# A change to a kernel

A Trainium2 kernel in raw Bass. Each change is traced through the code before it is run; then its result is given, and at the end why.

## The inputs

The reference program's inputs, by name, type and shape:

~~~text
x: float32 [1354, 256]
adj: float32 [1354, 1354]
L0_gnn_Wq: float32 [256, 256]
L0_gnn_bq: float32 [256]
L0_gnn_Wk: float32 [256, 256]
L0_gnn_bk: float32 [256]
L0_gnn_Wv: float32 [256, 256]
L0_gnn_bv: float32 [256]
L1_gnn_W_sa: float32 [256, 256]
L1_gnn_a_sa: float32 [1, 512]
L1_gnn_W_gcnb: float32 [256, 256]
L1_gnn_b_gcnb: float32 [256]
L1_gnn_Wa: float32 [1, 512]
L1_gnn_ba: float32 [1]
L1_gnn_Wb: float32 [1, 512]
L1_gnn_bb: float32 [1]
L2_gnn_W: float32 [256, 256]
L2_gnn_b: float32 [256]
L3_gnn_W: float32 [256, 256]
L3_gnn_U: float32 [256, 256]
~~~

## The kernel

This version passes the check below. Parts that the changes do not touch are left out, as marked.

~~~python
from contextlib import ExitStack
import concourse.bass as bass
from concourse import mybir
ALU = mybir.AluOpType
ACT = mybir.ActivationFunctionType
AX_X = mybir.AxisListType.X
F32 = mybir.dt.float32
F32R = mybir.dt.float32r
BF16 = mybir.dt.bfloat16
P = 128
N = 1354
D = 256
C = D // P
NB = -(-N // P)
# ... lines 15 to 17 left out
BANK = 512
PER = BANK // P
NG = -(-NB // PER)
NT = NG * NB
# ... lines 22 to 27 stand in the diff
TINY = 2.0 ** -60
HALF_SCALE = 0.5 * D ** -0.5
def rows(b):
    return LAST if b == NB - 1 else P
# ... lines 32 to 35 left out
class Banks:
    def __init__(self, scores, shifts, moved, values, sums):
        self.scores, self.shifts, self.moved, self.values, self.sums = scores, shifts, moved, values, sums
B0 = Banks([0, 1], [2, 3], [3, 7], [6, 5], [4, 5, 6, 7])
B3 = Banks([4, 5], [6, 7], [6, 7], [1, 2], [0, 1, 2, 3])
TURNED = [[2, 4] * 5 + [2], [3, 7] * 4 + [3, 3, 3], [7, 3] * 4 + [7, 6, 7], [3, 4] * 4 + [3, 0, 3]]
XB_BANKS, XA_BANKS = [4, 5, 6, 7], [0, 1, 2, 3]
P2_BANKS = [4, 5]
G2_BANKS = [[0, 1, 2, 3], [4, 5, 6, 7], [0, 1, 2]]
ITEMS = ([("g", b) for b in range(8)] + [("h", b) for b in range(4)] + [("left", 0)] + [("h", b) for b in range(4, 8)]
         + [("left", 1)] + [("g", b) for b in range(8, NB)] + [("h", b) for b in range(8, NB)] + [("left", 2)])
def graph_layers_kernel(nc, x, adjT, wq, wk, wvT, wsa, wgcn, w2, w3, w3T, u3T, asa, cols, rws, eye, out):
    with ExitStack() as ctx:
        def sb(name, shape, dt=F32, home=ctx):
            return home.enter_context(nc.sbuf_tensor(name, shape, dt))
        def sem(name):
            return ctx.enter_context(nc.semaphore(name))
        def sems(name, n):
            return [sem(f"{name}{k}") for k in range(n)]
        def f(ap):
            return ap.bitcast(F32)
        x_sb = sb("x_sb", [P, NB, D])
# ... lines 58 to 64 stand in the diff
            v3 = sb("v3", [P, NB, D], F32, late)
            w_ring = sb("w_ring", [P, RING, BANK], F32, late)
            total = sb("total", [P, 2, BANK], F32, late)
# ... lines 68 to 77 stand in the diff
        gram = sb("gram", [P, C, D])
        rows_sb = sb("rows_sb", [P, 3 * D + 2])
# ... lines 80 to 97 left out
        ez = sb("ez", [P, NB, 2])
        ral = sb("ral", [P, NB, 2])
# ... lines 100 to 106 stand in the diff
        g = [t[:, :].rearrange("p (b w) -> p b w", w=W) for t in (big_hi, big_lo)]
        tT = [t[:, 0:C * N].rearrange("p (c n) -> p c n", c=C) for t in (mid_hi, mid_lo)]
        hb = [t[:, :].rearrange("p (b c n) -> p b c n", c=C, n=P) for t in (mid_hi, mid_lo)]
        at = [t[:, 0:RING * BANK].rearrange("p (r n) -> p r n", r=RING) for t in (mid_hi, mid_lo)]
        def staged(k):
            return s_sb[:, k, :].rearrange("p (c n) -> p c n", c=C)
        w3T_sb, u3T_sb, uw, wq_sb, wk_sb = (staged(k) for k in (8, 9, 10, 11, 12))
        bq_rep = s_sb[:, 14, 0:C * P].rearrange("p (c n) -> p c n", c=C)
        left = s_sb[:, 0:3, :]
        t2 = s_sb[:, 3:7, :].rearrange("p (u h) (b d) -> p u (h b) d", u=2, d=D)
        vb = m_sb[:, :, :].rearrange("p u (h d) -> p (u h) d", d=D)
        bv_row, b2_row, bg_row, bab = rows_sb[:, 0:D], rows_sb[:, D:2 * D], rows_sb[:, 2 * D:3 * D], rows_sb[:, 3 * D:]
# ... lines 119 to 124 stand in the diff
            return t[0:rows(n % NB), n % RING, 0:CW[n // NB]]
        def adj_tile(n):
            gi, j = n // NB, n % NB
            return adjT_sb[0:rows(j), j, gi * BANK:gi * BANK + CW[gi]]
# ... lines 129 to 134 left out
        ps = ctx.enter_context(nc.psum_tensor("ps", [P, 8, BANK], F32))
# ... lines 136 to 139 left out
        cols_in, ident_in, w_in, wv_in, lw_in, row_in = (sem(n) for n in ("cols_in", "ident_in", "w_in", "wv_in", "lw_in",
                                                                          "row_in"))
        wsa_in, wg_in, w2_in, w3_in, asa_in = (sem(n) for n in ("wsa_in", "wg_in", "w2_in", "w3_in", "asa_in"))
        x_in, a_in = sems("x_in", NG), sems("a_in", 6)
        out_sent, pads_set, consts_set, prep_v = sem("out_sent"), sem("pads_set"), sem("consts_set"), sem("prep_v")
        gq_mm, rcol_mm, bcol_mm, uw_mm, gram_mm = (sem(n) for n in ("gq_mm", "rcol_mm", "bcol_mm", "uw_mm", "gram_mm"))
        rcol_set, bqk_set, uw_set, gram_set, wlr_set, wext_set = (
            sem(n) for n in ("rcol_set", "bqk_set", "uw_set", "gram_set", "wlr_set", "wext_set"))
        whi, wlo = sems("whi", 7), sems("wlo", 7)
        st, mv, veps, rstd, ln = (sem(n) for n in ("st", "mv", "veps", "rstd", "ln"))
        zd, zt, hhi, hlo = (sem(n) for n in ("zd", "zt", "hhi", "hlo"))
        x_add = sems("x_add", 4)
        t_mm, t_hi, t_lo = sems("t_mm", 2), sems("t_hi", 2), sems("t_lo", 2)
        v_mm, vhi, vlo = sems("v_mm", 2), sems("vhi", 2), sem("vlo")
# ... lines 154 to 163 stand in the diff
        ahi, alo, alo_odd, xb_mm, xa_mm = sem("ahi"), sem("alo"), sem("alo_odd"), sem("xb_mm"), sem("xa_mm")
        summed, masked, leaky_done, e_hi, e_f, e_lo = (
            sem(n) for n in ("summed", "masked", "leaky_done", "e_hi", "e_f", "e_lo"))
        zz_set, zz_max, t2_set, ez_set, al_set, ral_set, t2_scaled = (
            sem(n) for n in ("zz_set", "zz_max", "t2_set", "ez_set", "al_set", "ral_set", "t2_scaled"))
        rs_set, rsi_set, sal_set, joined, th_set = (sem(n) for n in ("rs_set", "rsi_set", "sal_set", "joined", "th_set"))
        p2_mm, biased, h2hi, h2lo, mask2, agg2 = (sem(n) for n in ("p2_mm", "biased", "h2hi", "h2lo", "mask2", "agg2"))
        eye_add, w_set, tot_add, tot_mm = sem("eye_add"), sem("w_set"), sem("tot_add"), sem("tot_mm")
        def wait(eng, s, value):
            if value > 0:
                eng.wait_ge(s, value)
# ... lines 175 to 180 left out
        def _(sp):
            def weight(dst, src, signal):
                sp.dma_start(dst, src.rearrange("(c p) n -> p c n", p=P)).then_inc(signal, 16)
# ... lines 184 to 186 left out
            def adj_part(gi, j0, j1, signal):
                at_ = slice(gi * BANK, gi * BANK + CW[gi])
                sp.dma_start(adjT_sb[:, j0:j1, at_], adjT[:, j0:j1, at_]).then_inc(signal, 16)
            sp.dma_start(cols_sb[:, :, :], cols).then_inc(cols_in, 16)
            x_part(0, 4, x_in[0])
# ... lines 192 to 212 stand in the diff
            sp.wait_ge(wlo[2], 1)
            weight(raw_a[:, :, 0:D], w2, w2_in)
            sp.wait_ge(wlo[3], 1)
            weight(raw_b[:, :, 0:D], w3, w3_in)
# ... lines 217 to 221 left out
        def _(pool):
# ... lines 223 to 226 left out
            def norm(layer, gi):
                b0, b1 = blocks(gi)[0], last_of(gi)
                pool.wait_ge(mv, NB * layer + b1)
                pool.tensor_scalar(mr_all[:, b0:b1, 1], mr_all[:, b0:b1, 1], EPS, None, ALU.add)
                pool.tensor_scalar(mr_all[:, b0:b1, 0], mr_all[:, b0:b1, 0], -1.0, None, ALU.mult).then_inc(veps, 1)
                pool.wait_ge(veps, NG * layer + gi + 1)
                pool.tensor_tensor(mr_all[:, b0:b1, 1], mr_all[:, b0:b1, 1], mhalf[:, 0:1].broadcast_to((P, b1 - b0)),
                                   ALU.pow).then_inc(rstd, 1)
# ... lines 235 to 245 stand in the diff
                                   ALU.add).then_inc(bv_add, 1)
            for gi in range(NG):
                norm(0, gi)
# ... lines 249 to 260 stand in the diff
                pool.tensor_scalar(right[:, b0:b1], sx[:, b0:b1, 0], TINY, None, ALU.mult).then_inc(right_set, 1)
                pool.tensor_tensor(ext[:, b0:b1, :], sx[:, b0:b1, 2:4], bab.unsqueeze(1).broadcast_to((P, b1 - b0, 2)),
                                   ALU.add).then_inc(right_set, 1)
            def adj_lo(n):
                pool.wait_ge(ahi, n + 1)
                wait(pool, xb_mm, n - 2)
                pool.tensor_tensor(ring(at[1], n), adj_tile(n), f(ring(at[0], n)), ALU.subtract).then_inc(alo_odd, 1)
            def plus_half(b):
                pool.wait_ge(zd, NB + b + 1)
                pool.tensor_scalar(x_sb[0:rows(b), b, :], x_sb[0:rows(b), b, :], 0.5, None, ALU.add).then_inc(half_add, 1)
# ... lines 271 to 293 left out
            def plus_eye(b):
                r, n = rows(b), (b // PER) * NB + b
                pool.wait_ge(mask2, n + 1)
                pool.tensor_tensor(adjT_sb[0:r, b, b * P:b * P + r], adjT_sb[0:r, b, b * P:b * P + r], ident[0:r, 0:r],
                                   ALU.add).then_inc(eye_add, 1)
# ... lines 299 to 305 left out
            norm(3, 0)
            for b in range(4, 8):
                plus_eye(b)
            norm(3, 1)
# ... lines 310 to 317 stand in the diff
                act.activation(dst, src, ACT.Copy, scale=scale).then_inc(whi[k], 1)
            def z(b, layer):
                act.wait_ge(ln, NG * layer + b // PER + 1)
                wait(act, zt, NB * layer + b - 3)
                act.activation(z_buf[:, b % 4, :], x_sb[:, b, :], ACT.Identity, bias=mr_all[:, b, 0:1],
                               scale=mr_all[:, b, 1:2]).then_inc(zd, 1)
            def h_hi(b, layer):
                act.wait_ge(zt, NB * layer + b + 1)
                if layer == 1 and b == 0:
                    act.wait_ge(s_mm[0], NT)
                if layer == 2 and b == 0:
                    act.wait_ge(xb_mm, NT)
                act.activation(h_block(b, layer)[0], turned(b, layer)[:, :, 0:rows(b)], ACT.Relu).then_inc(hhi, 1)
            def t_hi_part(gi, a):
                for m, bank in enumerate((B3 if a else B0).moved):
                    dst = tT[0][:, m, gi * BANK:gi * BANK + CW[gi]]
                    act.wait_ge(t_mm[a], 2 * gi + m + 1)
                    if a:
                        act.activation(dst, ps[:, bank, 0:CW[gi]], ACT.Copy, scale=TINY).then_inc(t_hi[a], 1)
                    else:
                        act.activation(dst, ps[:, bank, 0:CW[gi]], ACT.Identity, bias=bqk[:, m:m + 1]).then_inc(t_hi[a], 1)
            def values(b, a):
                bank = (B3 if a else B0).values[b % 2]
                act.wait_ge(v_mm[a], b + 1)
                dst = v3[0:rows(b), b, :] if a else v_hi[0:rows(b), b, 0:D]
                act.activation(dst, ps[0:rows(b), bank, 0:D], ACT.Copy).then_inc(vhi[a], 1)
            def exps(n):
                act.wait_ge(s_sub[0], n + 1)
# ... lines 346 to 361 stand in the diff
                act.activation(g[0][0:rows(b), b, :], ps[0:rows(b), bank, 0:W], ACT.Copy).then_inc(ghi, 1)
            def h1_hi(b):
                act.wait_ge(h_mm, b + 1)
                bank = ITEMS.index(("h", b)) % 3
                act.activation(sx[0:rows(b), b, :], ps[0:rows(b), bank, D:WA], ACT.Copy).then_inc(sx_set, 1)
                act.activation(v_hi[0:rows(b), b, 0:D], ps[0:rows(b), bank, 0:D], ACT.Copy).then_inc(h1hi, 1)
            def lay_left(gi):
                act.wait_ge(left_mm, gi + 1)
                bank = ITEMS.index(("left", gi)) % 3
# ... lines 371 to 402 stand in the diff
                    values(s + 2, 0)
                if s + 7 < NB:
                    z(s + 7, 0)
                if s == 6:
# ... lines 407 to 420 stand in the diff
                    act.wait_ge(t_mm[0], 2 * NG)
# ... lines 422 to 575 left out
            for s in range(NB):
# ... lines 577 to 589 left out
                if s == 10:
                    values(9, 1)
                    values(10, 1)
            def exp3(n):
                gi, j = n // NB, n % NB
# ... lines 595 to 605 stand in the diff
            def split_lo(k, dst, src, hi, scale=None):
                dve.wait_ge(whi[k], 1)
                if scale is None:
                    dve.tensor_tensor(dst, src, f(hi), ALU.subtract).then_inc(wlo[k], 1)
                else:
                    dve.scalar_tensor_tensor(out=dst, in0=src, scalar=scale, in1=f(hi), op0=ALU.mult,
                                             op1=ALU.subtract).then_inc(wlo[k], 1)
# ... lines 613 to 620 left out
            def h_lo(b, layer):
                hi, lo = h_block(b, layer)
                dve.wait_ge(hhi, NB * layer + b + 1)
                dve.scalar_tensor_tensor(out=lo, in0=turned(b, layer)[:, :, 0:rows(b)], scalar=0.0, in1=f(hi), op0=ALU.max,
                                         op1=ALU.subtract).then_inc(hlo, 1)
            def t_lo_part(gi, a):
                for m, bank in enumerate((B3 if a else B0).moved):
                    at_ = slice(gi * BANK, gi * BANK + CW[gi])
                    dve.wait_ge(t_hi[a], 2 * gi + m + 1)
                    if a:
                        dve.scalar_tensor_tensor(out=tT[1][:, m, at_], in0=ps[:, bank, 0:CW[gi]], scalar=TINY,
                                                 in1=f(tT[0][:, m, at_]), op0=ALU.mult, op1=ALU.subtract).then_inc(
                                                     t_lo[a], 1)
                    else:
                        dve.scalar_tensor_tensor(out=tT[1][:, m, at_], in0=ps[:, bank, 0:CW[gi]], scalar=bqk[:, m:m + 1],
                                                 in1=f(tT[0][:, m, at_]), op0=ALU.add, op1=ALU.subtract).then_inc(
                                                     t_lo[a], 1)
            def values_lo(b):
                r, bank = rows(b), B0.values[b % 2]
                dve.wait_ge(vhi[0], b + 1)
                dve.tensor_scalar(r_all[0:r, b:b + 1], ps[0:r, bank, D:D + 1], bqc[0:r, 0:1], None, ALU.add)
                dve.tensor_tensor(v_lo[0:r, b, 0:D], ps[0:r, bank, 0:D], f(v_hi[0:r, b, 0:D]), ALU.subtract).then_inc(vlo, 1)
            def add(n):
                gi, j = n // NB, n % NB
                dve.wait_ge(a_in[(0 if j < 3 else 1 if j < 6 else 2 if j < 9 else 3) if gi == 0 else 3 + gi], 16)
                dve.wait_ge(s_mm[0], n + 1)
                wait(dve, plo, n - SLOTS + 1)
                if n == 8:
                    dve.wait_ge(gram_mm, 1)
                if n == 11:
                    dve.wait_ge(bcol_mm, 1)
                dve.tensor_tensor(slot(n), ps[0:rows(j), B0.scores[n % 2], 0:CW[gi]], adj_tile(n),
                                  ALU.add).then_inc(s_add[0], 1)
            def top(gi, a, op):
# ... lines 655 to 660 left out
                if a == 0:
                    r = r_all[:, gi * PER:gi * PER + k]
                    dve.wait_ge(mx_red[0], gi + 1)
                    dve.tensor_tensor(mxr[:, gi % 2, 0:k], mxr[:, gi % 2, 0:k], r, ALU.add).then_inc(mx_sum, 1)
                    dve.wait_ge(mx_sum, gi + 1)
                    dve.tensor_tensor(mx[:, gi % 2, 0:k], mxr[:, gi % 2, 0:k], r, ALU.subtract).then_inc(mx_set[0], 1)
            def running(n, a, op):
                gi, j = n // NB, n % NB
# ... lines 669 to 693 stand in the diff
                for b in blocks(gi):
                    r, bank = rows(b), B0.sums[b % PER]
                    dve.reciprocal(rinv[0:r, b:b + 1], ps[0:r, bank, D:D + 1]).then_inc(rinv_set[0], 1)
                for b in blocks(gi):
                    r, bank = rows(b), B0.sums[b % PER]
                    dve.wait_ge(rinv_set[0], b + 1)
                    dve.scalar_tensor_tensor(out=x_sb[0:r, b, :], in0=ps[0:r, bank, 0:D], scalar=rinv[0:r, b:b + 1],
                                             in1=x_sb[0:r, b, :], op0=ALU.mult, op1=ALU.add).then_inc(x_add[0], 1)
            def g_lo(b):
                r, bank = rows(b), ITEMS.index(("g", b)) % 3
                dve.wait_ge(ghi, b + 1)
                dve.tensor_tensor(g[1][0:r, b, :], ps[0:r, bank, 0:W], f(g[0][0:r, b, :]), ALU.subtract).then_inc(glo, 1)
            def h1_lo(b):
                r, bank = rows(b), ITEMS.index(("h", b)) % 3
# ... lines 708 to 721 stand in the diff
            dve.wait_ge(cols_in, 16)
# ... lines 723 to 726 left out
            def first_stats(gi):
                dve.wait_ge(x_in[gi], 32 if gi == NG - 1 else 16)
                for b in blocks(gi):
                    stats(b, 0)
                for b in blocks(gi):
                    aggr(b, 0)
            first_stats(0)
# ... lines 734 to 770 stand in the diff
                        dve.tensor_tensor_reduce(z_junk, raw_a[:, c, 0:D], asa_sb[:, 1 - s, :], 1.0, 0.0, ALU.mult, ALU.add,
# ... lines 772 to 798 stand in the diff
                    split_lo(3, wb_lo[:, :, :], raw_b[:, :, :], wb_hi[:, :, :])
# ... lines 800 to 804 left out
                if 38 <= s < 42:
                    h_lo(s - 38, 1)
# ... lines 807 to 815 stand in the diff
                wait(dve, xb_mm, n - 2)
                dve.tensor_tensor(ring(at[1], n), adj_tile(n), f(ring(at[0], n)), ALU.subtract).then_inc(alo, 1)
            def mask(n):
                dve.wait_ge(summed, n + 1)
                dve.scalar_tensor_tensor(out=sum1(n), in0=adj_tile(n), scalar=0.0, in1=sum1(n), op0=ALU.is_equal,
                                         op1=ALU.add).then_inc(masked, 1)
# ... lines 822 to 825 left out
            def e_lo_part(n):
                dve.wait_ge(e_f, n + 1)
                wait(dve, xa_mm, n - 2)
# ... lines 829 to 991 left out
            def add3(n):
                gi, j = n // NB, n % NB
                dve.wait_ge(s_mm[1], n + 1)
# ... lines 995 to 1016 stand in the diff
                for b in blocks(gi):
                    r, bank = rows(b), B3.shifts[gi % 2]
                    dve.reciprocal(rinv[0:r, b:b + 1], ps[0:r, bank, b % PER:b % PER + 1]).then_inc(rinv_set[1], 1)
                for b in blocks(gi):
                    r, bank = rows(b), B3.sums[b % PER]
                    dve.wait_ge(rinv_set[1], b + 1)
                    dve.scalar_tensor_tensor(out=x_sb[0:r, b, :], in0=ps[0:r, bank, 0:D], scalar=rinv[0:r, b:b + 1],
                                             in1=x_sb[0:r, b, :], op0=ALU.mult, op1=ALU.add).then_inc(x_add[3], 1)
# ... lines 1025 to 1041 left out
            for s in range(NB, NT + LAG - 1):
                for gi in range(NG):
                    if s == NB * gi + 12:
                        top(gi, 1, ALU.min)
                    if gi < 2 and s == NB * gi + 26:
# ... lines 1047 to 1055 stand in the diff
        def _(pe):
            def turn(b, layer):
                pe.wait_ge(zd, NB * layer + b + 1)
                wait(pe, hlo, NB * layer + turned_before(b, layer) if turned_before(b, layer) else 0)
# ... lines 1060 to 1062 left out
            def weight_product(bank, lhsT, rhs):
                for m in range(C):
                    for c in range(C):
                        ins = pe.matmul(ps[:, bank, m * D:(m + 1) * D], lhsT[:, c, m * P:(m + 1) * P], rhs[:, c, :],
                                        start=(c == 0), stop=(c == C - 1))
                return ins
# ... lines 1069 to 1080 left out
            def values(b, a):
                layer = 3 if a else 0
                bank = (B3 if a else B0).values[b % 2]
                pe.wait_ge(hlo, NB * layer + b + 1)
                if a:
                    wait(pe, vhi[1], b - 1)
                else:
                    wait(pe, vlo, b - 1)
                n = D if a else W
                project(ps[0:rows(b), bank, 0:n], b, layer, (wb_hi, wb_lo), n).then_inc(v_mm[a], 1)
            def make_t(gi, a):
                layer = 3 if a else 0
                pe.wait_ge(hlo, NB * layer + last_of(gi))
                for m, bank in enumerate((B3 if a else B0).moved):
                    wait(pe, t_lo[a], 2 * (gi - 1) + m + 1)
                    at_ = slice(gi * BANK, gi * BANK + CW[gi])
                    for c in range(C):
                        ins = products(pe, ps[:, bank, 0:CW[gi]],
                                       (wa_hi[:, c, m * P:(m + 1) * P], wa_lo[:, c, m * P:(m + 1) * P]),
                                       (hT[0][:, c, at_], hT[1][:, c, at_]), c == 0, c == C - 1)
                    ins.then_inc(t_mm[a], 1)
            def score(n, a):
                gi, j = n // NB, n % NB
                banks, layer = (B3, 3) if a else (B0, 0)
                pe.wait_ge(t_lo[a], 2 * gi + 2)
                pe.wait_ge(hlo, NB * layer + (max(j + 1, 8) if a else j + 1))
                wait(pe, s_add[a], n - 1)
                at_, mine = slice(gi * BANK, gi * BANK + CW[gi]), slice(j * P, j * P + rows(j))
                for c in range(C):
                    ins = products(pe, ps[0:rows(j), banks.scores[n % 2], 0:CW[gi]],
                                   (hT[0][:, c, mine], hT[1][:, c, mine]), (tT[0][:, c, at_], tT[1][:, c, at_]),
                                   c == 0, c == C - 1)
                ins.then_inc(s_mm[a], 1)
            def turn_max(gi, a):
# ... lines 1115 to 1121 stand in the diff
                    k = b % PER
                    ins = pe.transpose(ps[:, bank, k * P:(k + 1) * P], m_sb[:, gi % 2, k * P:(k + 1) * P], ident[:, :])
                ins.then_inc(mt_mm[a], 1)
            def spread_max(gi, a):
# ... lines 1126 to 1131 left out
                ins.then_inc(mb_mm[a], 1)
            def weighted(n, banks, left_, right_, cols_, before_lo):
                gi, j = n // NB, n % NB
                k = rows(j)
                for b in blocks(gi):
                    mine = slice((b % PER) * P, (b % PER) * P + rows(b))
# ... lines 1138 to 1141 left out
                for b in blocks(gi):
                    mine = slice((b % PER) * P, (b % PER) * P + rows(b))
# ... lines 1144 to 1146 left out
            def aggregate0(n):
                gi = n // NB
                pe.wait_ge(phi, n + 1)
                if n == 0:
                    pe.wait_ge(hlo, NB)
                    pe.wait_ge(vlo, NB)
                    pe.wait_ge(t_lo[0], 2 * NG)
# ... lines 1154 to 1159 stand in the diff
            weight_column(6, wq_sb, bk_col).then_inc(rcol_mm, 1)
            pe.wait_ge(ident_in, 16)
# ... lines 1162 to 1166 left out
                ins = pe.matmul(ps[:, 5, C:C + 1], bq_rep[:, c, :], bk_col[:, c:c + 1],
                                start=(c == 0), stop=(c == C - 1))
# ... lines 1169 to 1196 stand in the diff
                    make_t(2, 0)
# ... lines 1198 to 1204 stand in the diff
                        pe.wait_ge(glo, b_ + 1)
                    elif kind_ == "h":
                        pe.wait_ge(h1lo, b_ + 1)
                        pe.wait_ge(sx_set, b_ + 1)
                    else:
                        pe.wait_ge(left_set, b_ + 1)
                return k % 3
            def project_g(b):
                pe.wait_ge(hlo, NB + b + 1)
                pe.wait_ge(wlo[3], 1)
                bank = item("g", b)
# ... lines 1216 to 1228 left out
            for s in range(NB, NT + LAG):
# ... lines 1230 to 1233 left out
                for gi in range(NG):
                    if s == NB * gi + 11:
                        turn_max(gi, 0)
# ... lines 1237 to 1243 stand in the diff
                if 38 <= s < 42:
# ... lines 1245 to 1262 left out
            def aggregate_a(n):
# ... lines 1264 to 1272 left out
                weighted(n, XA_BANKS, (p_hi, p_lo), (v_hi, v_lo), W, lambda: pe.wait_ge(e_lo, n + 1)).then_inc(xa_mm, 1)
# ... lines 1274 to 1284 left out
            lay_left(1)
            aggregate_b(0)
            aggregate_b(1)
            turn(8, 1)
            turn(9, 1)
            aggregate_b(2)
            project_g(8)
            turn(10, 1)
# ... lines 1293 to 1326 left out
            def aggregate2(n):
# ... lines 1328 to 1339 left out
                for b in blocks(gi):
                    mine = slice((b % PER) * P, (b % PER) * P + rows(b))
# ... lines 1342 to 1373 left out
            def aggregate3(n):
                gi, j = n // NB, n % NB
                k = rows(j)
                pe.wait_ge(w_set, n + 1)
# ... lines 1378 to 1380 left out
                if n % NB == 0:
                    wait(pe, x_add[3], last_of(gi - 1) if gi else 0)
                for b in blocks(gi):
                    mine = slice((b % PER) * P, (b % PER) * P + rows(b))
                    ins = pe.matmul(ps[0:rows(b), B3.sums[b % PER], 0:D], w_ring[0:k, n % RING, mine], v3[0:k, j, :],
                                    start=(j == 0), stop=(j == NB - 1))
# ... lines 1387 to 1393 stand in the diff
                                    total[:, gi % 2, k * P:k * P + rows(b)], ones[:, :], start=True, stop=True)
                ins.then_inc(tot_mm, 1)
            for s in range(NT + LAG):
# ... lines 1397 to 1455 left out
~~~

## The check

Each version is built for the chip and then run in the instruction-level simulator with its race detector on. The run must end, and the outputs must be finite and agree with the reference within bounds. A version can fail by a data race, a semaphore race, a deadlock, NaN or inf, wrong values, a read of memory that it has not written, or a refusal by the build. The simulator fills memory that was never written with NaN and refuses most reads of bytes that still belong to an earlier tile.

## Change 1, to the kernel above

~~~diff
--- before.py
+++ after.py
@@ -22,6 +22,7 @@
 CW = [min(BANK, N - g * BANK) for g in range(NG)]
 LAG = 15
 SLOTS = 15
+SLOTS3 = 18
 RING = 3
 LEAD = 8
 EPS = 1e-5
@@ -58,7 +59,9 @@
         adjT_sb = sb("adjT_sb", [P, NB, N])
         big_hi, big_lo = sb("big_hi", [P, NB * W], F32R), sb("big_lo", [P, NB * W], F32R)
         mid_hi, mid_lo = sb("mid_hi", [P, NB * C * P], F32R), sb("mid_lo", [P, NB * C * P], F32R)
-        p_hi, p_lo = sb("p_hi", [P, RING, BANK], F32R), sb("p_lo", [P, RING, BANK], F32R)
+        with ExitStack() as early:
+            p_hi, p_lo = sb("p_hi", [P, RING, BANK], F32R, early), sb("p_lo", [P, RING, BANK], F32R, early)
+        more = sb("more", [P, 2 * RING, BANK])
         with ExitStack() as early:
             v_hi, v_lo = sb("v_hi", [P, NB, W], F32R, early), sb("v_lo", [P, NB, W], F32R, early)
         with ExitStack() as late:
@@ -68,10 +71,9 @@
         sb("v_home", [P, 2 * NB * W])
         with ExitStack() as early:
             asa_sb = sb("asa_sb", [P, 2, D], F32, early)
-        nz = sb("nz", [P, 2, BANK], BF16)
+        nz = sb("nz", [P, N + 2], BF16)
         s_sb = sb("s_sb", [P, SLOTS, BANK])
         m_sb = sb("m_sb", [P, 2, BANK])
-        mb_sb = sb("mb_sb", [P, BANK])
         wa_hi, wa_lo = sb("wa_hi", [P, C, WA], F32R), sb("wa_lo", [P, C, WA], F32R)
         wb_hi, wb_lo = sb("wb_hi", [P, C, W], F32R), sb("wb_lo", [P, C, W], F32R)
         raw_a, raw_b = sb("raw_a", [P, C, WA]), sb("raw_b", [P, C, W])
@@ -100,7 +102,6 @@
         rs1 = sb("rs1", [P, NB])
         rsi = sb("rsi", [P, NB])
         sal = sb("sal", [P, NB])
-        degp = sb("degp", [P, NB, NG])
         deg = sb("deg", [P, NB])
         rdeg = sb("rdeg", [P, NB])
         hT = [t[:, 0:C * N].rearrange("p (c n) -> p c n", c=C) for t in (big_hi, big_lo)]
@@ -119,6 +120,9 @@
         bq_col, bk_col = cols_sb[:, 0, :], cols_sb[:, 1, :]
         def slot(n):
             return s_sb[0:rows(n % NB), n % SLOTS, 0:CW[n // NB]]
+        def slot3(n):
+            k = n % SLOTS3
+            return (s_sb[:, k, :] if k < SLOTS else more[:, k - SLOTS, :])[0:rows(n % NB), 0:CW[n // NB]]
         def sum1(n):
             return s_sb[0:rows(n % NB), 9 + n % 6, 0:CW[n // NB]]
         def ring(t, n):
@@ -154,10 +158,10 @@
         s_mm, s_add, s_max, s_sub = sems("s_mm", 2), sems("s_add", 2), sems("s_max", 2), sems("s_sub", 2)
         mt_mm, mx_red, mx_sum, mx_set, mb_mm = (sems("mt_mm", 2), sems("mx_red", 2), sem("mx_sum"), sems("mx_set", 2),
                                                 sems("mb_mm", 2))
-        mb_set = sems("mb_set", 2)
         phi, pf, plo, agg = sem("phi"), sems("pf", 2), sem("plo"), sems("agg", 2)
         bv_add, rinv_set = sem("bv_add"), sems("rinv_set", 2)
-        nz_set, nz_sum, deg_sum, rdeg_set = sem("nz_set"), sem("nz_sum"), sem("deg_sum"), sem("rdeg_set")
+        idle_set = sem("idle_set")
+        nz_set, nz_sum, rdeg_set = sem("nz_set"), sem("nz_sum"), sem("rdeg_set")
         g_mm, ghi, glo, h_mm, h1hi, h1lo, sx_set = (
             sem(n) for n in ("g_mm", "ghi", "glo", "h_mm", "h1hi", "h1lo", "sx_set"))
         left_mm, left_set, right_set, half_add = sem("left_mm"), sem("left_set"), sem("right_set"), sem("half_add")
@@ -192,21 +196,21 @@
             weight(wq_sb, wq, w_in)
             weight(wk_sb, wk, w_in)
             sp.dma_start(ident[:, :], eye).then_inc(ident_in, 16)
+            weight(w3T_sb, w3T, lw_in)
+            weight(u3T_sb, u3T, lw_in)
             x_part(4, 8, x_in[1])
             weight(raw_b[:, :, 0:D], wvT, wv_in)
             x_part(8, NB - 1, x_in[2])
             sp.wait_ge(pads_set, 1)
             sp.dma_start(x_sb[0:LAST, NB - 1, :], x[(NB - 1) * P:N, :]).then_inc(x_in[2], 16)
             adj_part(0, 0, 3, a_in[0])
-            weight(w3T_sb, w3T, lw_in)
-            weight(u3T_sb, u3T, lw_in)
             adj_part(0, 3, 6, a_in[1])
             adj_part(0, 6, 9, a_in[2])
             adj_part(0, 9, NB, a_in[3])
             sp.dma_start(rows_sb[:, :], rws.partition_broadcast(P)).then_inc(row_in, 16)
-            adj_part(1, 0, NB, a_in[4])
             weight(raw_a[:, :, 0:D], wsa, wsa_in)
             sp.dma_start(asa_sb[:, :, :], asa.partition_broadcast(P)).then_inc(asa_in, 16)
+            adj_part(1, 0, NB, a_in[4])
             adj_part(2, 0, NB, a_in[5])
             sp.wait_ge(wlo[1], 1)
             weight(raw_b[:, :, 0:D], wgcn, wg_in)
@@ -235,11 +239,6 @@
                 pool.wait_ge(rstd, NG * layer + gi + 1)
                 pool.tensor_tensor(mr_all[:, b0:b1, 0], mr_all[:, b0:b1, 0], mr_all[:, b0:b1, 1],
                                    ALU.mult).then_inc(ln, 1)
-            def shift(n, a):
-                gi, j = n // NB, n % NB
-                pool.wait_ge(mb_set[a], gi + 1)
-                pool.wait_ge(s_max[a], 10 * (gi + 1))
-                pool.tensor_tensor(slot(n), slot(n), mb_sb[0:rows(j), 0:CW[gi]], ALU.subtract).then_inc(s_sub[a], 1)
             def add_bv(b):
                 pool.wait_ge(zd, b + 1)
                 pool.tensor_tensor(x_sb[0:rows(b), b, :], x_sb[0:rows(b), b, :], bv_row[0:rows(b), :],
@@ -249,12 +248,8 @@
             pool.wait_ge(row_in, 16)
             for b in range(NB):
                 add_bv(b)
-            for n in range(NT):
-                shift(n, 0)
-                if n == 19:
-                    norm(1, 0)
-                if n == 30:
-                    norm(1, 1)
+            norm(1, 0)
+            norm(1, 1)
             def sides(gi):
                 b0, b1 = blocks(gi)[0], last_of(gi)
                 pool.wait_ge(sx_set, b1)
@@ -310,8 +305,15 @@
             for b in range(8, NB):
                 plus_eye(b)
             norm(3, 2)
+            def add_total(n):
+                gi, j = n // NB, n % NB
+                pool.wait_ge(w_set, n + 1)
+                if j:
+                    wait(pool, tot_add, 10 * gi + j - 1)
+                    r = total[0:rows(j), gi % 2, 0:CW[gi]]
+                    pool.tensor_tensor(r, r, slot3(n), ALU.add).then_inc(tot_add, 1)
             for n in range(NT):
-                shift(n, 1)
+                add_total(n)
         @block.scalar
         def _(act):
             def split(k, dst, src, scale=1.0):
@@ -346,16 +348,10 @@
                 wait(act, agg[0], n - 2)
                 act.activation(ring(p_hi, n), slot(n), ACT.Exp, scale=2.0).then_inc(phi, 1)
                 act.activation(slot(n), slot(n), ACT.Exp, scale=2.0).then_inc(pf[0], 1)
-            def copy_max(gi, a):
-                bank = (B3 if a else B0).shifts[gi % 2]
-                act.wait_ge(mb_mm[a], gi + 1)
-                wait(act, s_sub[a], NB * gi)
-                act.activation(mb_sb[:, 0:CW[gi]], ps[:, bank, 0:CW[gi]], ACT.Copy).then_inc(mb_set[a], 1)
             def degree(k):
-                u = nz[0:rows(k % NB), k % 2, 0:CW[k // NB]]
+                u = nz[0:rows(k), 0:N]
                 act.wait_ge(nz_set, k + 1)
-                act.activation(u, u, ACT.Copy, accum_out=degp[0:rows(k % NB), k % NB, k // NB:k // NB + 1]).then_inc(
-                    nz_sum, 1)
+                act.activation(u, u, ACT.Copy, accum_out=deg[0:rows(k), k:k + 1]).then_inc(nz_sum, 1)
             def g_hi(b):
                 act.wait_ge(g_mm, b + 1)
                 bank = ITEMS.index(("g", b)) % 3
@@ -371,32 +367,30 @@
                 act.activation(left[:, gi, 0:CW[gi]], ps[:, bank, 0:CW[gi]], ACT.Copy, scale=TINY).then_inc(left_set, 1)
             z(0, 0)
             z(1, 0)
-            h_hi(0, 0)
-            z(2, 0)
-            h_hi(1, 0)
-            z(3, 0)
             act.wait_ge(gq_mm, 1)
             split(0, wa_hi[:, :, 0:D], ps[:, 3, :].rearrange("p (c n) -> p c n", c=C), HALF_SCALE)
+            z(2, 0)
+            h_hi(0, 0)
+            z(3, 0)
+            h_hi(1, 0)
             h_hi(2, 0)
             h_hi(3, 0)
+            act.wait_ge(uw_mm, 1)
+            act.activation(uw, ps[:, 1, :].rearrange("p (c n) -> p c n", c=C), ACT.Copy).then_inc(uw_set, 1)
+            z(4, 0)
             act.wait_ge(wv_in, 16)
             act.wait_ge(rcol_set, 1)
             split(1, wb_hi[:, :, :], raw_b[:, :, :])
-            z(4, 0)
-            z(5, 0)
-            h_hi(4, 0)
-            values(0, 0)
             act.wait_ge(bqk_set, 1)
             t_hi_part(0, 0)
+            act.wait_ge(gram_mm, 1)
+            act.activation(gram[:, :, :], ps[:, 0, :].rearrange("p (c n) -> p c n", c=C), ACT.Copy).then_inc(gram_set, 1)
+            h_hi(4, 0)
+            z(5, 0)
+            values(0, 0)
             values(1, 0)
-            act.wait_ge(uw_mm, 1)
-            act.activation(uw, ps[:, 7, :].rearrange("p (c n) -> p c n", c=C), ACT.Copy).then_inc(uw_set, 1)
             z(6, 0)
             for s in range(NB):
-                if s == 2:
-                    act.wait_ge(gram_mm, 1)
-                    act.activation(gram[:, :, :], ps[:, 1, :].rearrange("p (c n) -> p c n", c=C),
-                                   ACT.Copy).then_inc(gram_set, 1)
                 if 1 <= s and s + 4 < NB:
                     h_hi(s + 4, 0)
                 if s + 2 < NB:
@@ -407,14 +401,13 @@
                     t_hi_part(1, 0)
                 if s == 9:
                     t_hi_part(2, 0)
+                if 6 <= s:
+                    degree(s - 6)
             for s in range(NB, NT + 13):
-                if s - NB < NT:
-                    degree(s - NB)
-                for gi in range(NG):
-                    if s == NB * gi + 13:
-                        copy_max(gi, 0)
                 if s >= 13:
                     exps(s - 13)
+                if 6 <= s < NB + 6:
+                    degree(s - 6)
                 if s == 14:
                     act.wait_ge(wext_set, 1)
                     act.wait_ge(wsa_in, 16)
@@ -595,11 +588,9 @@
                 act.wait_ge(s_sub[1], n + 1)
                 if j == 0:
                     wait(act, tot_mm, gi - 1)
-                    act.activation(total[0:rows(j), gi % 2, 0:CW[gi]], slot(n), ACT.Exp, scale=-1.0 / TINY)
-                act.activation(slot(n), slot(n), ACT.Exp, scale=-1.0 / TINY).then_inc(pf[1], 1)
+                    act.activation(total[0:rows(j), gi % 2, 0:CW[gi]], slot3(n), ACT.Exp, scale=-1.0 / TINY)
+                act.activation(slot3(n), slot3(n), ACT.Exp, scale=-1.0 / TINY).then_inc(pf[1], 1)
             for n in range(NT):
-                if n % NB == 0:
-                    copy_max(n // NB, 1)
                 exp3(n)
         @block.vector
         def _(dve):
@@ -669,25 +660,30 @@
                 if j == 0:
                     return
                 dve.wait_ge(s_add[a], n + 1)
-                m = m_sb[0:rows(j), gi % 2, 0:CW[gi]]
+                m, mine = m_sb[0:rows(j), gi % 2, 0:CW[gi]], slot3 if a else slot
                 if j == 1:
                     wait(dve, mt_mm[a], gi - 1)
-                    dve.tensor_tensor(m, slot(n - 1), slot(n), op).then_inc(s_max[a], 1)
+                    dve.tensor_tensor(m, mine(n - 1), mine(n), op).then_inc(s_max[a], 1)
                 else:
                     dve.wait_ge(s_max[a], 10 * gi + j - 1)
-                    dve.tensor_tensor(m, m, slot(n), op).then_inc(s_max[a], 1)
+                    dve.tensor_tensor(m, m, mine(n), op).then_inc(s_max[a], 1)
+            def shift(n, a):
+                gi, j = n // NB, n % NB
+                bank, mine = (B3 if a else B0).shifts[gi % 2], slot3 if a else slot
+                dve.wait_ge(mb_mm[a], gi + 1)
+                dve.wait_ge(s_max[a], 10 * (gi + 1))
+                dve.tensor_tensor(mine(n), mine(n), ps[0:rows(j), bank, 0:CW[gi]], ALU.subtract).then_inc(s_sub[a], 1)
             def weights_lo(n):
                 dve.wait_ge(pf[0], n + 1)
                 wait(dve, agg[0], n - 2)
                 dve.tensor_tensor(ring(p_lo, n), slot(n), f(ring(p_hi, n)), ALU.subtract).then_inc(plo, 1)
             def nonzero(k):
-                wait(dve, nz_sum, k - 1)
+                wait(dve, nz_sum, k)
                 if k == 0:
                     dve.wait_ge(wext_set, 1)
-                if k in (0, 11, 22):
-                    dve.wait_ge(a_in[3 if k == 0 else 3 + k // NB], 16)
-                dve.tensor_scalar(nz[0:rows(k % NB), k % 2, 0:CW[k // NB]], adj_tile(k), 0.0, None,
-                                  ALU.not_equal).then_inc(nz_set, 1)
+                    for part in a_in:
+                        dve.wait_ge(part, 16)
+                dve.tensor_scalar(nz[0:rows(k), 0:N], adjT_sb[0:rows(k), k, :], 0.0, None, ALU.not_equal).then_inc(nz_set, 1)
             def add_out(gi):
                 dve.wait_ge(agg[0], NB * (gi + 1))
                 dve.wait_ge(bv_add, NB)
@@ -708,14 +704,14 @@
                 dve.wait_ge(h1hi, b + 1)
                 dve.tensor_tensor(v_lo[0:r, b, 0:D], ps[0:r, bank, 0:D], f(v_hi[0:r, b, 0:D]),
                                   ALU.subtract).then_inc(h1lo, 1)
+            dve.memset(m_sb[:, :, :], 0.0).then_inc(idle_set, 1)
             dve.memset(f(v_hi[:, :, D:D + 1]), 1.0)
             dve.memset(f(v_hi[:, :, D + 1:W]), 0.0)
             dve.memset(f(v_lo[:, :, D:W]), 0.0)
             dve.memset(raw_b[:, :, D + 1:W], 0.0)
             dve.memset(ones[:, :], 1.0)
-            dve.memset(degp[:, :, :], 1.0)
+            dve.memset(deg[:, :], 1.0)
             dve.memset(r_all[:, :], 0.0)
-            dve.memset(m_sb[:, 0, CW[2]:BANK], 0.0)
             dve.memset(sx[:, :, :], 0.0)
             dve.memset(zz[:, :, :], 0.0)
             dve.memset(rs1[:, :], 1.0)
@@ -734,37 +730,28 @@
             first_stats(1)
             dve.wait_ge(gq_mm, 1)
             split_lo(0, wa_lo[:, :, 0:D], ps[:, 3, :].rearrange("p (c n) -> p c n", c=C), wa_hi[:, :, 0:D], HALF_SCALE)
-            h_lo(0, 0)
             dve.wait_ge(rcol_mm, 1)
             dve.tensor_scalar(raw_b[:, :, D:D + 1], ps[:, 6, 0:C].unsqueeze(2), HALF_SCALE, None,
                               ALU.mult).then_inc(rcol_set, 1)
-            h_lo(1, 0)
-            first_stats(2)
+            h_lo(0, 0)
             dve.wait_ge(bcol_mm, 1)
             dve.tensor_scalar(bqk[:, :], ps[:, 5, 0:C], HALF_SCALE, None, ALU.mult)
             dve.tensor_scalar(bqc[:, :], ps[:, 5, C:C + 1], HALF_SCALE, None, ALU.mult).then_inc(bqk_set, 1)
+            h_lo(1, 0)
             h_lo(2, 0)
             h_lo(3, 0)
+            first_stats(2)
             split_lo(1, wb_lo[:, :, :], raw_b[:, :, :], wb_hi[:, :, :])
             dve.wait_ge(bqk_set, 1)
+            t_lo_part(0, 0)
             h_lo(4, 0)
             values_lo(0)
-            t_lo_part(0, 0)
             values_lo(1)
-            for s in range(NB):
-                if 1 <= s and s + 4 < NB:
-                    h_lo(s + 4, 0)
-                add(s)
-                running(s, 0, ALU.max)
-                if s + 2 < NB:
-                    values_lo(s + 2)
-                if s == 6:
-                    t_lo_part(1, 0)
-                if s == 9:
-                    t_lo_part(2, 0)
+            z_junk = s_sb[:, 14, 0:D]
             def weights1():
                 dve.wait_ge(asa_in, 16)
                 dve.wait_ge(wsa_in, 16)
+                dve.wait_ge(bcol_mm, 1)
                 for c in range(C):
                     for s in range(2):
                         wait(dve, wlr_set, 2 * c + s)
@@ -772,27 +759,43 @@
                                                  wlr[:, c, s:s + 1]).then_inc(wlr_set, 1)
                 dve.wait_ge(wlr_set, 4)
                 dve.tensor_copy(raw_a[:, :, D:D + 2], wlr[:, :, :]).then_inc(wext_set, 1)
-            z_junk = s_sb[:, 14, 0:D]
+            for s in range(NB):
+                if 1 <= s and s + 4 < NB:
+                    h_lo(s + 4, 0)
+                add(s)
+                running(s, 0, ALU.max)
+                if s == 4:
+                    weights1()
+                if s >= 5:
+                    nonzero(s - 5)
+                if s + 2 < NB:
+                    values_lo(s + 2)
+                if s == 6:
+                    t_lo_part(1, 0)
+                if s == 9:
+                    t_lo_part(2, 0)
             def weights1_b():
                 dve.wait_ge(wlo[1], 1)
                 dve.tensor_copy(raw_b[:, :, D:D + 1], cols_sb[:, 2, :].unsqueeze(2))
                 dve.tensor_copy(raw_b[:, :, D + 1:W], cols_sb[:, 4, :].unsqueeze(2)).then_inc(wext_set, 1)
             for s in range(NB, NT + LAG - 1):
                 if s == NB:
-                    weights1()
                     weights1_b()
                 for gi in range(NG):
                     if s == NB * gi + 12:
                         top(gi, 0, ALU.max)
                     if gi < 2 and s == NB * gi + 26:
                         add_out(gi)
+                if s < NT:
+                    add(s)
+                if 13 <= s < NT + 13:
+                    shift(s - 13, 0)
+                if s < NT:
+                    running(s, 0, ALU.max)
                 if s >= 14:
                     weights_lo(s - 14)
-                if s < NT:
-                    add(s)
-                    running(s, 0, ALU.max)
-                if s - NB < NT:
-                    nonzero(s - NB)
+                if s < 16:
+                    nonzero(s - 5)
                 if s == 16:
                     split_lo(2, wa_lo[:, :, :], raw_a[:, :, :], wa_hi[:, :, :])
                 if s == 19:
@@ -807,9 +810,7 @@
                 if 39 <= s < 43:
                     g_lo(s - 39)
                 if s == 45:
-                    dve.wait_ge(nz_sum, NT)
-                    dve.tensor_reduce(deg[:, :], degp[:, :, :], AX_X, ALU.add).then_inc(deg_sum, 1)
-                    dve.wait_ge(deg_sum, 1)
+                    dve.wait_ge(nz_sum, NB)
                     dve.reciprocal(rdeg[:, :], deg[:, :]).then_inc(rdeg_set, 1)
             def adj_lo(n):
                 dve.wait_ge(ahi, n + 1)
@@ -995,22 +996,17 @@
                 for b in range(NB):
                     if (b // PER) * NB + b == n:
                         dve.wait_ge(eye_add, b + 1)
-                wait(dve, w_set, n - SLOTS + 1)
-                dve.scalar_tensor_tensor(out=slot(n), in0=adj_tile(n), scalar=0.0,
+                if n >= SLOTS3:
+                    k = n - SLOTS3
+                    dve.wait_ge(w_set, k + 1)
+                    wait(dve, tot_add, 10 * (k // NB) + k % NB)
+                dve.scalar_tensor_tensor(out=slot3(n), in0=adj_tile(n), scalar=0.0,
                                          in1=ps[0:rows(j), B3.scores[n % 2], 0:CW[gi]], op0=ALU.is_le,
                                          op1=ALU.subtract).then_inc(s_add[1], 1)
-            def add_total(n):
-                gi, j = n // NB, n % NB
-                if j == 0:
-                    return
-                dve.wait_ge(pf[1], n + 1)
-                r = total[0:rows(j), gi % 2, 0:CW[gi]]
-                wait(dve, tot_add, 10 * gi + j - 1)
-                dve.tensor_tensor(r, r, slot(n), ALU.add).then_inc(tot_add, 1)
             def times_s(n):
                 dve.wait_ge(pf[1], n + 1)
                 wait(dve, agg[1], n - 2)
-                dve.tensor_tensor(ring(w_ring, n), slot(n), adj_tile(n), ALU.mult).then_inc(w_set, 1)
+                dve.tensor_tensor(ring(w_ring, n), slot3(n), adj_tile(n), ALU.mult).then_inc(w_set, 1)
             def out3(gi):
                 dve.wait_ge(tot_mm, gi + 1)
                 dve.wait_ge(agg[1], NB * (gi + 1))
@@ -1047,9 +1043,11 @@
                         out3(gi)
                 if s < NT:
                     add3(s)
+                if 13 <= s < NT + 13:
+                    shift(s - 13, 1)
+                if s < NT:
                     running(s, 1, ALU.min)
                 if s >= 14:
-                    add_total(s - 14)
                     times_s(s - 14)
             out3(2)
         @block.tensor
@@ -1115,7 +1113,7 @@
                 bank = (B3 if a else B0).shifts[gi % 2]
                 pe.wait_ge(s_max[a], 10 * (gi + 1))
                 if gi == 2:
-                    pe.wait_ge(mb_set[a], 1)
+                    pe.wait_ge(s_sub[a], NB)
                     if a:
                         pe.wait_ge(rinv_set[1], PER)
                 for b in blocks(gi):
@@ -1154,6 +1152,9 @@
                 if n % NB == 0:
                     wait(pe, x_add[0], last_of(gi - 1) if gi else 0)
                 weighted(n, B0.sums, (p_hi, p_lo), (v_hi, v_lo), W, lambda: pe.wait_ge(plo, n + 1)).then_inc(agg[0], 1)
+            pe.wait_ge(idle_set, 1)
+            for k in range(14):
+                pe.matmul(ps[:, 0, 0:D], m_sb[:, 0, 0:P], m_sb[:, 1, 0:D], start=True, stop=True)
             pe.wait_ge(w_in, 32)
             weight_product(3, wq_sb, wk_sb).then_inc(gq_mm, 1)
             pe.wait_ge(cols_in, 16)
@@ -1169,28 +1170,24 @@
             ins.then_inc(bcol_mm, 1)
             turn(2, 0)
             turn(3, 0)
+            pe.wait_ge(lw_in, 32)
+            weight_product(1, u3T_sb, w3T_sb).then_inc(uw_mm, 1)
             pe.wait_ge(wlo[0], 1)
+            pe.wait_ge(bqk_set, 1)
+            make_t(0, 0)
+            pe.wait_ge(uw_set, 1)
+            weight_product(0, w3T_sb, uw).then_inc(gram_mm, 1)
             turn(4, 0)
             pe.wait_ge(wlo[1], 1)
-            pe.wait_ge(bqk_set, 1)
             values(0, 0)
-            make_t(0, 0)
             values(1, 0)
-            pe.wait_ge(lw_in, 32)
-            pe.wait_ge(t_lo[0], 2)
-            weight_product(7, u3T_sb, w3T_sb).then_inc(uw_mm, 1)
+            pe.wait_ge(gram_set, 1)
             for s in range(NB):
                 if 1 <= s and s + 4 < NB:
                     turn(s + 4, 0)
-                if s == 3:
-                    pe.wait_ge(gram_set, 1)
                 score(s, 0)
                 if s + 2 < NB:
                     values(s + 2, 0)
-                if s == 1:
-                    pe.wait_ge(uw_set, 1)
-                    pe.wait_ge(s_add[0], 2)
-                    weight_product(1, w3T_sb, uw).then_inc(gram_mm, 1)
                 if s == 6:
                     make_t(1, 0)
                 if s == 9:
@@ -1198,7 +1195,7 @@
             def item(kind, b):
                 k = ITEMS.index((kind, b))
                 if k < 3:
-                    pe.wait_ge(*((mb_set[0], NG) if k == 2 else (s_add[0], NT)))
+                    pe.wait_ge(s_sub[0] if k == 2 else s_add[0], NT)
                 else:
                     kind_, b_ = ITEMS[k - 3]
                     if kind_ == "g":
@@ -1237,7 +1234,7 @@
                     if s == NB * gi + 12:
                         spread_max(gi, 0)
                 if s == 36:
-                    pe.wait_ge(mb_set[0], 2)
+                    pe.wait_ge(s_sub[0], 2 * NB)
                     pe.wait_ge(x_add[0], 2 * PER)
                     turn(0, 1)
                     turn(1, 1)
@@ -1387,7 +1384,7 @@
                 ins.then_inc(agg[1], 1)
             def add_up(gi):
                 pe.wait_ge(tot_add, 10 * (gi + 1))
-                pe.wait_ge(mb_set[1], gi + 1)
+                pe.wait_ge(s_sub[1], NB * (gi + 1))
                 for b in blocks(gi):
                     k = b % PER
                     ins = pe.matmul(ps[0:rows(b), B3.shifts[gi % 2], k:k + 1],
~~~

### Trace

1. Hunks in order.
 - `SLOTS3 = 18`.
 - `p_hi`/`p_lo` share bytes with the new `more`.
 - `nz` becomes [P, 1356] BF16. `mb_sb` and `degp` go.
 - `slot3` is added. `mb_set` and `deg_sum` go, `idle_set` comes.
 - SP moves the lw and wsa/asa loads earlier.
 - Pool loses `shift` and gains `add_total` for layer 3.
 - ACT loses `copy_max`, `degree` handles a whole row block, and its prologue is reordered.
 - DVE gains `shift`, reading PSUM banks `shifts`. `nonzero` is per block, `weights1` moves to s == 4, and the loop order changes.
 - DVE clears `m_sb`. `slot3` has its own reuse waits.
 - PE's `turn_max`, `item`, the wait at s == 36 and `add_up` now wait on `s_sub`. PE runs 14 idle matmuls and uses banks 1 and 0 for uw and gram.

2. Space. `p_hi` plus `p_lo` take 2*3*512*4 = 12288 bytes, and `more` takes 6*512*4 = 12288. `nz` grows from 2048 to 2712, while `mb_sb` gives back 2048. The total falls.

3. Idle matmuls. `dve.memset(m_sb[:, :, :], 0.0).then_inc(idle_set, 1)` precedes `pe.wait_ge(idle_set, 1)`, so both F32 operands are written. Bank 0 is next written by PE itself (gram), with `start=True`. The Trainium skill's tensor engine page says matmuls complete in program order. That also puts the idle reads of `m_sb` before `s_mm`, on which the first `running` write depends.

4. Does the prologue block?
 - PE: gq, rcol, bcol, turn(2), turn(3), uw, make_t(0,0), gram, turn(4), values.
 - turn(3) needs z(3), which ACT issues after `split(0)` and h_hi(0). The second block's h_lo(1) follows DVE's wait on `bcol_mm`, which PE signals before turn(2).
 - uw goes to bank 1 and ACT sets `uw_set` before it waits on later work. make_t(0,0) needs hlo 4, met by h_lo(3).
 - Bank 3 is free through `wlo[0]`, and bank 5 through `bqk_set`. `pe.wait_ge(gram_set, 1)` frees bank 0 before score(0).
 No cycle shows here.

5. `nz` lies over `asa_sb`. nonzero(0) at s = 5 waits `wext_set` >= 1, raised by the copy after `wlr_set` 4, so the asa reads are over. It also waits all six `a_in`; SP issues adj_part(2) ahead of its `wlo[1]` wait. nonzero(1) at s = 6 waits `nz_sum` 1, from degree(0) at ACT s = 6 after t_hi_part(1,0), which needs only make_t(1,0) at PE s = 6. nonzero(8) at s = 13 needs degree(7), which follows exps(0), which needs shift(0); shift(0) is earlier in that same DVE trip. Blocks run 0..5 then 6..10, and degree 0..4 then 5..10: 11 each, matching `nz_sum` >= NB.

6. Slots in layer 0. `add(s)` now precedes `weights_lo(s - 14)`. add(15) waits plo >= 1, met by weights_lo(0) at s = 14; add(32) waits plo >= 18, met by weights_lo(17) at s = 31. shift(0) at s = 13 waits `mb_mm` 1 (PE s = 12) and `s_max` 10 (running(10) at s = 10). These counts close.

7. Bank 2 and bank 3 under `shift`. turn_max(2), at PE s = 33, waits `s_sub[0]` >= 11; shift(10) is at DVE s = 23. At PE s = 36 the wait is `s_sub[0]` >= 22; shift(21) is at DVE s = 34. Both are met early, and turn(0,1) may then write bank 3.

8. Can `item` be met? The new line is `pe.wait_ge(s_sub[0] if k == 2 else s_add[0], NT)`. NG = 3 and NB = 11, so NT = 33. `ITEMS` starts ("g",0), ("g",1), ("g",2), so k == 2 is ("g",2). `project_g` calls `bank = item("g", b)`, hence project_g(2) waits for `s_sub[0]` >= 33. The old wait was `mb_set[0]` >= 3, a count from ACT's three copies.
 Only `shift(n, 0)` raises `s_sub[0]`, now on DVE: `if 13 <= s < NT + 13: shift(s - 13, 0)`. The 33rd increment is shift(32), issued at s = 45.

9. What does DVE do before s = 45? The same loop has `if 39 <= s < 43: g_lo(s - 39)`.
 - s = 39: shift(26), then g_lo(0), waiting ghi >= 1. project_g(0) has k = 0 and needs `s_add[0]` 33, met at s = 32.
 - s = 40: shift(27), then g_lo(1), ghi >= 2. k = 1, the same condition.
 - s = 41: shift(28) brings `s_sub[0]` to 29. Then g_lo(2) executes `dve.wait_ge(ghi, b + 1)`, that is ghi >= 3.
 ghi is raised by ACT's `g_hi`, which first has `act.wait_ge(g_mm, b + 1)`. The third `g_mm` belongs to project_g(2), held at `s_sub[0]` >= 33 with the value at 29.
 DVE cannot pass g_lo(2) to reach shift(29)..shift(32). The cycle is DVE g_lo(2) -> ACT g_hi(2) -> PE project_g(2) -> DVE shift(32).

10. Could something break it? Before the change, shifts ran on Pool, and the wait did not count shifts. Now they share DVE's strict FIFO, which the Trainium skill's PSUM page states for VectorE. The exact placement of project_g(2) on PE is among left-out lines, but no placement helps: it waits for 33 wherever it stands, and the printed g_lo(2) precedes shift(32).

11. Remaining places. For layer 3, add3(18) waits `w_set` 1 (times_s(0) at s = 14); `tot_add` has no wait for that j = 0 slot. add3(19) waits `w_set` 2 and `tot_add` 1, so both readers of slot 1 are done. `add_total` on Pool waits `w_set`, which follows `pf[1]` and hence the j = 0 write of `total`. It touches SBUF only, legal for Pool. `add_up(0)` waits `s_sub[1]` 11, met by shift(10) at s = 23. No earlier fault appears there.

12. Weighing. The prologue, `nz` and slot recycling close by counts. The circular wait at DVE s = 41 holds on every schedule, with `s_sub[0]` stuck at 29 against 33. The forecast is a deadlock in the transition from layer 0 to layer 1, before any layer 3 change is reached.

Verdict before the run: it deadlocks (chance of passing: 4 in 100).

### Result

The version deadlocked.

~~~text
DeadlockException: Deadlock detected!
simulate(): machine quiescent with 33 timeline(s) still parked — deadlock:
  core 0 I-160: parked on SemWait { wait: SyncWait { sync_type: semaphore, id: 150, ant_name: Some("mv"), wait_mode: sem_ge_imm, wait_value: Some(19), wait_reg: None }, receive_overhead_ns: 35 }
  core 0 I-2082: parked on SemWait { wait: SyncWait { sync_type: semaphore, id: 156, ant_name: Some("hhi"), wait_mode: sem_ge_imm, wait_value: Some(15), wait_reg: None }, receive_overhead_ns: 7 }
[cut]
~~~

## Trying a fix

Steps 8 to 10 found the `s_sub[0]` wait. The cut message shows `hhi` >= 15, `h_lo(3, 1)` at s = 41, just before `g_lo(2)`, with `s_sub[0]` at 29; `mv` >= 19 is Pool's `norm(1, 1)`. Bank 2 needs 33, so `shift(29..32)` must come earlier.

~~~diff
--- before.py
+++ after.py
@@ -789,6 +789,9 @@
                 if s < NT:
                     add(s)
-                if 13 <= s < NT + 13:
+                if 13 <= s < 2 * NB + 13:
                     shift(s - 13, 0)
+                if s == 2 * NB + 13:
+                    for n in range(2 * NB, NT):
+                        shift(n, 0)
                 if s < NT:
                     running(s, 0, ALU.max)
~~~

At s = 35 `shift(22)` already needed `mb_mm[0]` 3 and `s_max[0]` 30; `shift(23)` to `shift(32)` need nothing more. `s_sub[0]` therefore reaches 33 before `h_lo(0, 1)` at s = 38, and bank 2 stays guarded. Each shift still touches its own slot, in order, and no space is added. The remaining risk is a later fault, hidden so far, in layer 3 or in left-out lines. Chance of passing: 84 in 100.

The patched version passed the check.

The pass confirms the first try's cause: with `shift(22)` to `shift(32)` all issued in trip s = 35, `s_sub[0]` reaches 33 before `h_lo(0, 1)` and the wait for bank 2 is met. The patch cures the fault, and the shifts stay on DVE. It gives up the spread of the third group over trips 35 to 45; `weights_lo(21)` now stands behind all eleven. The patched version was not run on a chip.

## Why change 1 failed

The rule is in the code: a queue cannot wait for an increment standing behind its own dependent wait. Before the change item 2 waited for `mb_set[0]`, raised by ACT's `copy_max`, and Pool did the shifts, so no shift stood behind `h_lo` or `g_lo` on DVE. The Trainium skill's PSUM page calls VectorE's queue strict FIFO, so a chip would hang too (not run).

The trace in hindsight. Steps 8 and 9 decided it, with counts that recompute correctly. Step 9 is false in where DVE stops: "Then g_lo(2) executes `dve.wait_ge(ghi, b + 1)`". In trip 41 `h_lo(3, 1)` stands first and is what parked, so g_lo(2) is not reached; step 9 left out the h_lo calls of trips 39 to 41. That DVE could not have passed g_lo(2) either still holds. How `hhi` >= 15 hangs on project_g(2) rests on left-out lines of PE and ACT; it is inferred, and the pass after only the shifts moved supports it. The printed part of the message gives no value of `s_sub[0]`; the 29 is counted from the code. Step 10 holds in that project_g(2) waits for 33 wherever it stands. The failing run settled that the prologue and the loop run as far as trip 41 on DVE, and showed nothing of layer 3. The pass of the patched version shows that no second fault was hidden there. Step 11 had found none.

To carry over. When work moves from one engine's queue to another and a bank guard is retargeted to its semaphore, list everything on the new queue that stands before the last increment, and check whether any of it depends on the instruction behind the guard.
